# A change to a kernel

A Trainium2 kernel in raw Bass. Each change is traced through the code before it is run; then its result is given, and at the end why.

## The inputs

From the reference program:

~~~python
kernel_name = 'mk_seq_postln_d1_jaxref_r4_2d740a'
_drawn_inputs = setup_inputs
def setup_inputs(seed: int=0):
    np.random.seed(seed)
    _w = jnp.asarray
    def _L0_attn_setup():
        import jax, jax.numpy as jnp
        import numpy as np
        B, T, C = (2, 512, 512)
        NH, NKV, HD = (16, 8, 64)
        SOFTCAP = 50.0
        ROPE_BASE = 10000.0
        def _rotate_half(x):
            x1, x2 = (x[..., :x.shape[-1] // 2], x[..., x.shape[-1] // 2:])
            return jnp.concatenate((-x2, x1), axis=-1)
        def _rope_cos_sin(t, head_dim, dtype):
            inv_freq = 1.0 / ROPE_BASE ** (jnp.arange(0, head_dim, 2, dtype=jnp.int32).astype(jnp.float32) / head_dim)
            pos = jnp.arange(t, dtype=jnp.float32)
            freqs = pos[:, None] * inv_freq[None, :]
            emb = jnp.concatenate((freqs, freqs), axis=-1)
            return (jnp.cos(emb).astype(dtype)[None, None], jnp.sin(emb).astype(dtype)[None, None])
        key = jax.random.key(seed)
        ks = jax.random.split(key, 5)
        s = 0.02
        return {'X': jax.random.normal(ks[0], (B, T, C), dtype=jnp.float32), 'Wq': jax.random.normal(ks[1], (C, NH * HD), dtype=jnp.float32) * s, 'Wk': jax.random.normal(ks[2], (C, NKV * HD), dtype=jnp.float32) * s, 'Wv': jax.random.normal(ks[3], (C, NKV * HD), dtype=jnp.float32) * s, 'Wo': jax.random.normal(ks[4], (NH * HD, C), dtype=jnp.float32) * s}
    _L0_attn_in = _L0_attn_setup()
    def _L0_ffn_setup():
        import jax, jax.numpy as jnp
        import numpy as np
        EPS = 1e-07
        def per_token_quant_int8(x, eps=EPS):
            absmax = jnp.max(jnp.abs(x), axis=-1, keepdims=True)
            scale = jnp.maximum(absmax, eps) / 127.0
            q = jnp.clip(jnp.round(x / scale), -128, 127).astype(jnp.int8)
            return (q, scale)
        key = jax.random.key(seed)
        k1, k2, k3, k4 = jax.random.split(key, 4)
        B, S, IN, OUT = (4, 1024, 512, 512)
        x = jax.random.normal(k1, (B, S, IN), dtype=jnp.float32)
        weight = jax.random.randint(k2, (OUT, IN), -127, 128, dtype=jnp.int32).astype(jnp.int8)
        w_scale = jax.random.uniform(k3, (OUT, 1), dtype=jnp.float32) * 0.01 + 0.0001
        bias = jax.random.normal(k4, (OUT,), dtype=jnp.float32)
        return {'x': x, 'weight': weight, 'w_scale': w_scale, 'bias': bias}
    _L0_ffn_in = _L0_ffn_setup()
    _d = {'L0_attn_X': _L0_attn_in['X'], 'L0_attn_Wq': _L0_attn_in['Wq'], 'L0_attn_Wk': _L0_attn_in['Wk'], 'L0_attn_Wv': _L0_attn_in['Wv'], 'L0_attn_Wo': _L0_attn_in['Wo'], 'L0_ffn_weight': _L0_ffn_in['weight'], 'L0_ffn_w_scale': _L0_ffn_in['w_scale'], 'L0_ffn_bias': _L0_ffn_in['bias']}
    _x0 = _d['L0_attn_X']
    _d['L0_attn_X'] = jax.random.normal(jax.random.fold_in(jax.random.key(seed), 1), (4, 1024, 512), dtype=_x0.dtype)
    del _x0
    return _d
def setup_inputs(seed=0):
    import zlib
    import numpy as np
    out = dict(_drawn_inputs(seed))
    spreads = {}
    factors = {'L0_attn_Wq': 8.0, 'L0_attn_Wk': 8.0}
    for name, (base, spread) in spreads.items():
        noise = np.random.default_rng([zlib.crc32(name.encode()), seed]).standard_normal(out[name].shape)
        drawn = base * np.exp(spread * noise) if base else spread * noise
        out[name] = jnp.asarray(drawn.astype(out[name].dtype))
    for name, factor in factors.items():
        out[name] = (out[name] * factor).astype(out[name].dtype)
    return out
~~~

## The kernel

This version passes the check below. Parts that the changes do not touch are left out, as marked.

~~~python
from contextlib import ExitStack
import numpy as np
import concourse.bass as bass
from concourse import mybir
ALU = mybir.AluOpType
ACT = mybir.ActivationFunctionType
F32 = mybir.dt.float32
F32R = mybir.dt.float32r
BF16 = mybir.dt.bfloat16
F16 = mybir.dt.float16
I8 = mybir.dt.int8
I32 = mybir.dt.int32
AX_X = mybir.AxisListType.X
P = 128
NH, NKV, HD = 16, 8, 64
SOFTCAP = 50.0
SCORE_SCALE = 256.0 ** -0.5
ROPE_BASE = 10000.0
QUANT_EPS, LN_EPS = 1e-7, 1e-5
ROUND = 12582912.0
# ... lines 21 to 31 stand in the diff
    rope_sin: bass.AP,
    out: bass.AP,
):
    B, T, C = X.shape
    NT = T // P
    KC = C // P
    REP = NH // NKV
    KO = NH * HD // P
    QKV = (REP + 2) * HD
    NQK = REP + 1
    VW = HD + 1
    QT = NT // 2
    assert (T, C, REP, HD, KC) == (1024, 512, 2, 64, 4)
    SCORE_TILES = [[(0, 0)], [(0, 1), (0, 7)], [(0, 2), (0, 6)], [(0, 3), (0, 5)], [(0, 4), (1, 4)],
                   [(1, 0)], [(1, 1), (1, 7)], [(1, 2), (1, 6)], [(1, 3), (1, 5)]]
    NS = len(SCORE_TILES)
# ... lines 48 to 53 stand in the diff
        for head, kt in SCORE_TILES[s]:
            n = T - kt * P
            found.append((head, kt, col, n))
            col += n
# ... lines 58 to 81 stand in the diff
        sin = sb("sin", [P, NT, HD])
        ident = sb("ident", [P, P])
        ident16 = sb("ident16", [P, P], BF16)
        w_scale = sb("w_scale", [P, C])
        bias = sb("bias", [P, C])
        rot = sb("rot", [P, 2, NQK * HD])
        rot_sin = sb("rot_sin", [P, NQK * HD])
        x_in = sb("x_in", [P, XRING, C])
        z = sb("z", [P, 2, C])
        q16 = sb("q16", [P, C], BF16)
        q16T = sb("q16T", [P, KC, P], BF16)
        f16 = sb("f16", [P, C], F16)
        recip = sb("recip", [P, 2, QT, 1])
        stats = sb("stats", [P, 2, 6])
        mv = sb("mv", [P, 2, 2])
        veps = sb("veps", [P, 2])
        rstd = sb("rstd", [P, 2])
        shift = sb("shift", [P, 2])
        minus_half = sb("minus_half", [P, 1])
        eps = sb("eps", [P, 1])
        amax = sb("amax", [P, 2])
        in_scale = sb("in_scale", [P, 4])
        inv_scale = sb("inv_scale", [P, 1])
        blocks = probs[:, :, :].rearrange("p a (h c) -> p (a h) c", h=2)
        x1 = blocks[:, 0:2, :]
        ffn = blocks[:, 2:2 + FRING, :]
        q_big = blocks[:, 5, :]
        ps = ctx.enter_context(nc.psum_tensor("ps", [P, 8, 512], F32))
        S_BANK, PV_BANK, PROJ_BANK, TR_BANK = 0, 4, 6, 7
        scores = ps[:, 0:4, :].rearrange("p (a h) c -> p a (h c)", a=2)
        pv = ps[:, PV_BANK:PV_BANK + 2, 0:QT * VW].rearrange("p a (q e) -> p a q e", e=VW)
# ... lines 113 to 119 stand in the diff
        wo_raw = sem("wo_raw")
# ... lines 121 to 138 stand in the diff
        rot_mul = sem("rot_mul")
        proj_read = sem("proj_read")
        rotated = sem("rotated")
# ... lines 142 to 144 left out
        scored = sem("scored")
        capped = sem("capped")
# ... lines 147 to 153 left out
        yT_lo = sem("yT_lo")
        o_done = sem("o_done")
        x1_done = sem("x1_done")
# ... lines 157 to 180 left out
        def rows_upto(b, t):
            return b * NT + (t + 1)
        def x1_upto(b, t):
            return rows_upto(b, t) + 1
# ... lines 185 to 189 left out
        def pairs_upto(b, j, t):
            return b * (NKV * NT) + (j * NT + t + 1)
        def splits_upto(b, j, t):
            return b * (NKV * NT // 2) + (j * NT + t + 1) // 2
        def scores_upto(b, g):
            return b * (NKV * NS) + (g + 1)
        def pv_upto(b, g, head=1):
            j, s = divmod(g, NS)
            n = s + 1 + (s > MIXED or (s == MIXED and head == 1))
# ... lines 199 to 208 stand in the diff
            return (j + 2, 0) if k == NS - 1 and j + 2 < NKV else None
        def turn_in(j, k):
            return (j + 1, k - 1) if j + 1 < NKV and k >= 2 and k % 2 == 0 else None
        def pv_in(j, k):
            if k < 2:
# ... lines 214 to 271 stand in the diff
                         Wo.rearrange("(k p) n -> p k n", p=P)).then_inc(wo_raw, 16)
            sp.wait_ge(wo_hi_done, 1)
            sp.dma_start(wo_scratch[:, 0:KO * C], flat_y[:, KO * C:2 * KO * C]).then_inc(wo_stored, 16)
# ... lines 275 to 320 stand in the diff
                mm.then_inc(qk_turned, 1)
            def score(b, j, s):
                g = j * NS + s
                if s == 0:
                    pe.wait_ge(qk_ready, splits_upto(b, j, NT - 1))
                if g >= 2:
                    pe.wait_ge(capped, scores_upto(b, g - 2))
                for head, kt, col, n in strips(s):
                    keys = slice(kt * P, (kt + 1) * P)
                    done = 0
                    while done < n:
# ... lines 332 to 334 left out
                        for part in (0, 1):
                            mm = nc.tensor.matmul(scores[:, g % 2, c:c + w], qkT[:, j % 2, 2 + part, keys],
                                                  qkT[:, j % 2, head, q0:q0 + w], start=(part == 0), stop=(part == 1))
                        done += w
                mm.then_inc(scored, 1)
            def weigh(b, j, s, only):
                g = j * NS + s
                pe.wait_ge(masked, scores_upto(b, g))
# ... lines 343 to 347 left out
                if s == 0:
                    pe.wait_ge(proj_read, pairs_upto(b, j, NT - 1))
                for head, kt, col, n in strips(s):
                    if only is not None and head != only:
                        continue
                    for q in range(kt, NT):
                        c = col + (q - kt) * P
                        bank = q // QT
# ... lines 356 to 359 left out
                        mm = nc.tensor.matmul(pv[:, bank, q % QT, :], probs[:, g % PRING, c:c + P],
                                              v[:, j % 2, kt, :], start=start, stop=True, skip_group_check=True)
                mm.then_inc(pv_done, 1)
            def turn_y(b, t):
                if t == 0:
                    pe.wait_ge(head_out, heads_upto(b, NKV - 1, 1))
                if t >= 2:
                    pe.wait_ge(yT_lo, rows_upto(b, t - 2))
                for k in range(KO):
                    mm = nc.tensor.transpose(scores[:, t % 2, k * P:(k + 1) * P],
# ... lines 370 to 384 stand in the diff
                pe.wait_ge(q_done, rows_upto(b, t))
                for k in range(KC):
                    mm = nc.tensor.transpose(q16_ps[:, k * P:(k + 1) * P], q16[:, k * P:(k + 1) * P], ident16[:, :])
# ... lines 388 to 405 stand in the diff
                for j in range(NKV):
                    for k in range(NS):
                        before, behind = pv_in(j, k)
                        for at in before:
                            weigh(b, *at)
                        if at := turn_in(j, k):
                            turn_qk(b, *at)
                        score(b, j, k)
                        if at := proj_in(j, k):
                            project(b, *at)
                        for at in behind:
                            weigh(b, *at)
                weigh(b, NKV - 1, NS - 2, None)
                weigh(b, NKV - 1, NS - 1, None)
            def row_phase(b):
                turn_y(b, 0)
                for t in range(NT):
                    if t + 1 < NT:
                        turn_y(b, t + 1)
                    if t >= 2:
                        turn_q(b, t - 2)
                    project_out(b, t, 0)
# ... lines 428 to 438 stand in the diff
                next_rows_steps(first_pair, tail, b + 1, b)
            attention(B - 1)
            row_phase(B - 1)
            next_rows_steps(first_pair, tail, None, B - 1)
        @block.scalar
        def _(act):
            for k in range(KC):
                act.wait_ge(w_loaded[k], 48)
                for raw, c0, c1 in ((raw_q, 0, REP * HD), (raw_k, REP * HD, NQK * HD), (raw_v, NQK * HD, QKV)):
                    cp = nc.scalar.activation(w_split[:, 0, k, :, c0:c1],
# ... lines 449 to 465 stand in the diff
                for n, dst, src, part in ((0, 0, 0, 0), (1, 0, HD, 0), (2, 0, 0, 1), (2, HD, 0, 1)):
                    cp = nc.scalar.activation(
                        qkT[dst:dst + HD, j % 2, n, rows].rearrange("p (i c) -> p i c", i=2),
                        turned_qk[src:src + HD, :, part, :], ACT.Copy)
                cp.then_inc(qk_hi, 1)
            def cap(b, g):
                act.wait_ge(scored, scores_upto(b, g))
                if g >= PRING:
                    act.wait_ge(pv_done, pv_upto(b, g - PRING))
                nc.scalar.activation(probs[:, g % PRING, :], scores[:, g % 2, :], ACT.Tanh,
                                     scale=SCORE_SCALE / SOFTCAP).then_inc(capped, 1)
            def exponent(b, g):
                act.wait_ge(capped, scores_upto(b, g))
                nc.scalar.activation(probs[:, g % PRING, :], probs[:, g % PRING, :], ACT.Exp,
# ... lines 480 to 486 stand in the diff
                act.wait_ge(shift1, rows_upto(b, t))
                if t >= 2:
                    act.wait_ge(x2_done, rows_upto(b, t - 2))
                nc.scalar.activation(z[:, t % 2, :], x1[:, t % 2, :], ACT.Identity, bias=shift[:, 0:1],
                                     scale=rstd[:, 0:1]).then_inc(z_done, 1)
            def norm2(b, t):
# ... lines 493 to 495 left out
            def store(b, t):
                act.wait_ge(normed, rows_upto(b, t))
                act.dma_start(out_rows[b, t], ffn[:, t % FRING, :]).then_inc(out_stored[t % FRING], 16)
            def keep_q(b, t):
# ... lines 500 to 510 stand in the diff
                    for k in range(NS):
                        g = j * NS + k
# ... lines 513 to 518 stand in the diff
            def row_phase(b):
                split_y(b, 0)
                for t in range(NT):
                    if t + 1 < NT:
                        split_y(b, t + 1)
                    if t >= 4:
                        store(b, t - 4)
                    if t >= 2:
                        keep_q(b, t - 2)
                    if t >= 1:
# ... lines 529 to 554 stand in the diff
                    sub = nc.vector.tensor_tensor(
# ... lines 556 to 578 stand in the diff
                cos_t = cos[:, t, :].unsqueeze(1).unsqueeze(1).broadcast_to([P, NQK, 2, HD // 2])
                sin_t = sin[:, t, :].rearrange("p (s d) -> p s d", s=2).unsqueeze(1).broadcast_to(
                    [P, NQK, 2, HD // 2])
                turned = rot[:, t % 2, :].rearrange("p (h s d) -> p h s d", h=NQK, s=2)
                if (j, t) != (0, 0):
                    dve.wait_ge(rotated, pairs_upto(b, j, t - 1))
                nc.vector.tensor_tensor(rot_sin[:, :].rearrange("p (h s d) -> p h s d", h=NQK, s=2), swapped,
                                        sin_t, ALU.mult)
# ... lines 587 to 593 stand in the diff
            def split_qk(b, j, t):
                dve.wait_ge(qk_hi, splits_upto(b, j, t))
                rows = slice((t - 1) * P, (t + 1) * P)
                for n, hi, dst, src, part in ((0, 0, HD, 0, 0), (1, 1, HD, HD, 0), (3, 2, 0, 0, 1), (3, 2, HD, 0, 1)):
                    sub = nc.vector.tensor_tensor(
                        qkT[dst:dst + HD, j % 2, n, rows].rearrange("p (i c) -> p i c", i=2),
                        turned_qk[src:src + HD, :, part, :],
                        qkT[0:HD, j % 2, hi, rows].rearrange("p (i c) -> p i c", i=2).bitcast(F32), ALU.subtract)
                sub.then_inc(qk_ready, 1)
            def finish_head(b, j, head):
                dve.wait_ge(pv_done, pv_upto(b, j * NS + (MIXED if head == 0 else NS - 1), head))
                if (j, head) != (0, 0):
                    dve.wait_ge(head_out, heads_upto(b, j, head - 1))
                nc.vector.reciprocal(recip[:, :, :, :], pv[:, :, :, HD:VW]).then_inc(recip_done, 1)
                dve.wait_ge(recip_done, heads_upto(b, j, head))
                h = j * REP + head
                nc.vector.tensor_tensor(
                    y[:, :, h * HD:(h + 1) * HD].rearrange("p (a q) d -> p a q d", a=2), pv[:, :, :, 0:HD],
# ... lines 612 to 626 stand in the diff
                    dve.wait_ge(shift1, rows_upto(b, t - 1))
                nc.vector.bn_stats(stats[:, 0, :], x1[:, t % 2, :]).then_inc(stat1, 1)
                dve.wait_ge(stat1, rows_upto(b, t))
# ... lines 630 to 635 left out
            def quantise(b, t):
# ... lines 637 to 654 left out
                nc.vector.tensor_scalar(q16[:, :], q_big, ROUND, None, ALU.subtract).then_inc(q_done, 1)
            def rescale(b, t):
# ... lines 657 to 662 left out
            def stats2(b, t):
# ... lines 664 to 666 left out
                nc.vector.bn_stats(stats[:, 1, :], ffn[:, t % FRING, :]).then_inc(stat2, 1)
                dve.wait_ge(stat2, rows_upto(b, t))
                dve.sem_inc(wait_passed, 1)
# ... lines 670 to 684 stand in the diff
                            finish_head(b, j, 0)
                        if at := turn_in(j, k):
# ... lines 687 to 692 stand in the diff
            def row_phase(b):
                split_y(b, 0)
                for t in range(NT):
# ... lines 696 to 699 left out
                    if t >= 1:
                        quantise(b, t - 1)
                    if t >= 3:
                        stats2(b, t - 3)
                    if t >= 2:
                        rescale(b, t - 2)
# ... lines 706 to 720 stand in the diff
        def _(pool):
            nc.gpsimd.memset(minus_half[:, :], -0.5).then_inc(const_zero, 1)
            nc.gpsimd.memset(eps[:, :], LN_EPS).then_inc(const_zero, 1)
            nc.gpsimd.memset(ident[:, :], 0.0).then_inc(const_zero, 1)
            nc.gpsimd.memset(ident16[:, :], 0.0).then_inc(const_zero, 1)
            pool.wait_ge(const_zero, 4)
            for i in (ident, ident16):
                nc.gpsimd.affine_select(out=i[:, :], in_=i[:, :], compare_op=ALU.not_equal, fill=1.0, base=0,
                                        pattern=[[-1, P]], channel_multiplier=1).then_inc(const_made, 1)
            def mask(b, g):
                pool.wait_ge(exped, scores_upto(b, g))
                pool.sem_inc(wait_passed, 1)
                found = strips(g % NS)
                view = probs[:, g % PRING, 0:P]
                step = found[1][2] if len(found) > 1 else P
                diag = bass.AP(tensor=view.tensor, offset=view.offset,
                               ap=[[PRING * T, P], [step, len(found)], [1, P]])
                nc.gpsimd.affine_select(out=diag, in_=diag, compare_op=ALU.is_ge, fill=0.0, base=0,
# ... lines 739 to 748 left out
            def residual2(b, t):
                pool.wait_ge(scaled, 1 + rows_upto(b, t))
                if t >= 1:
                    pool.wait_ge(x2_done, rows_upto(b, t - 1))
                nc.gpsimd.tensor_tensor(f16[:, :], ffn[:, t % FRING, :], bias[:, :], ALU.add).then_inc(biased, 1)
# ... lines 754 to 761 stand in the diff
                for t in range(NT + 3):
                    if 0 <= t - 1 < NT:
                        inverse_std(b, t - 1, 0, mv1, veps1, rstd1, z_done)
# ... lines 765 to 768 left out
_INS = ["L0_attn_X", "L0_attn_Wq", "L0_attn_Wk", "L0_attn_Wv", "L0_attn_Wo", "L0_ffn_weight",
        "L0_ffn_w_scale", "L0_ffn_bias"]
def rope_tables(T):
    inv_freq = (1.0 / np.float32(ROPE_BASE) ** (np.arange(0, HD, 2, dtype=np.float32) / np.float32(HD))
                ).astype(np.float32)
    angle = (np.arange(T, dtype=np.float32)[:, None] * inv_freq[None, :]).astype(np.float32)
    sine = np.sin(angle).astype(np.float32)
    return np.cos(angle).astype(np.float32), np.concatenate([-sine, sine], axis=1)
def kernel(**inputs):
    import concourse.bacc as bacc
# ... lines 779 to 786 stand in the diff
    result = nc.dram_tensor("result", (B, T, C), F32, kind="ExternalOutput").ap()
    attention_block(nc, *args, result)
    r = run_bass_kernel_spmd(nc, [arrays], core_ids=[0])
    return r.results[0]["result"]
~~~

## The check

Each version is built for the chip and then run in the instruction-level simulator with its race detector on. The run must end, and the outputs must be finite and agree with the reference within bounds. A version can fail by a data race, a semaphore race, a deadlock, NaN or inf, wrong values, a read of memory that it has not written, or a refusal by the build. The simulator fills memory that was never written with NaN and refuses most reads of bytes that still belong to an earlier tile.

## Change 1, to the kernel above

~~~diff
--- before.py
+++ after.py
@@ -21,11 +21,12 @@
 def attention_block(
     nc: bass.Bass,
     X: bass.AP,
+    X_T: bass.AP,
     Wq: bass.AP,
     Wk: bass.AP,
     Wv: bass.AP,
     Wo: bass.AP,
-    ffn_weight: bass.AP,
+    ffn_weight_T: bass.AP,
     ffn_w_scale: bass.AP,
     ffn_bias: bass.AP,
     rope_cos: bass.AP,
@@ -48,6 +49,8 @@
     MIXED = 4
     PRING = 3
     XRING = 3
+    XU = 4
+    XW = T // XU
     FRING = 3
     def strips(s):
         col, found = 0, []
@@ -58,24 +61,30 @@
         return found
     wo_scratch = nc.dram_tensor("wo_split", [P, 2 * KO * C], F32, kind="Internal").ap()
     x_rows = X.rearrange("b (t p) c -> b t p c", p=P)
+    x_cols = X_T.rearrange("b (k p) (u c) -> b u p k c", p=P, c=XW)
     out_rows = out.rearrange("b (t p) c -> b t p c", p=P)
     with ExitStack() as ctx:
+        place = {}
         def sb(name, shape, dt=F32):
+            place[name] = nc.sbuf_base
             return ctx.enter_context(nc.sbuf_tensor(name, shape, dt))
+        def over(name, base, shape, dt, skip=0):
+            return nc.alloc_sbuf_tensor_at(name, shape, dt, offset=place[base] + skip)
         def sem(name):
             return ctx.enter_context(nc.semaphore(name))
         w_split = sb("w_split", [P, 2, KC, NKV, QKV], F32R)
-        xw = sb("xw", [P, 2 * KC * T], F32R)
-        xT = xw[:, :].rearrange("p (s k t) -> p s k t", s=2, k=KC)
-        wo = xw[:, :].rearrange("p (s k n) -> p s k n", s=2, k=KO)
+        xT = sb("xT", [P, 2, KC, T], F32R)
+        x_raw = over("x_raw", "xT", [P, KC, T], F32, skip=4 * KC * T)
         y = sb("y", [P, NT, NH * HD])
         qkT = sb("qkT", [P, 2, 4, T], F32R)
-        yT = qkT[:, :, :, :].rearrange("p a b t -> p a (b t)").rearrange(
-            "p a (s k n) -> p a s k n", a=2, s=2, n=P)[:, :, :, 0:KO, :]
+        wo = over("wo", "qkT", [P, 2, KO, C], F32R)
         flat_y = y[:, :, :].rearrange("p a c -> p (a c)")
         raw_q, raw_k, raw_v = (flat_y[:, c0 * KC * HD:(c0 + n) * KC * HD].rearrange("p (k c) -> p k c", k=KC)
                                for c0, n in ((0, NH), (NH, NKV), (NH + NKV, NKV)))
         v = sb("v", [P, 2, NT, VW])
+        even_y_hi = sb("even_y_hi", [P, KO, P], F32R)
+        odd_y_hi = over("odd_y_hi", "v", [P, KO, P], F32R)
+        y_lows = over("y_lows", "y", [P, NT, KO, P], F32R)
         probs = sb("probs", [P, PRING, T])
         ffn_wT = sb("ffn_wT", [P, KC, C], BF16)
         cos = sb("cos", [P, NT, HD // 2])
@@ -113,7 +122,6 @@
         turned_qk = ps[:, TR_BANK, :].rearrange("p (i n c) -> p i n c", i=2, n=2)
         q16_ps = ps[:, PV_BANK, 0:C // 2].bitcast(BF16)
         ffn_ps = ps[:, PV_BANK + 1, :]
-        ffn_turn_ps = ps[:, PV_BANK:PV_BANK + 2, :].bitcast(BF16).rearrange("p a (h c) -> p (a h) c", h=2)
         w_loaded = [sem(f"w_loaded{k}") for k in range(KC)]
         w_hi_done = sem("w_hi_done")
         w_lo_done = sem("w_lo_done")
@@ -121,18 +129,18 @@
         wo_hi_done = sem("wo_hi_done")
         wo_lo_done = sem("wo_lo_done")
         wo_stored = sem("wo_stored")
-        wo_loaded = sem("wo_loaded")
+        wo_hi_loaded = sem("wo_hi_loaded")
+        wo_lo_loaded = sem("wo_lo_loaded")
+        ones_set = sem("ones_set")
         ffn_loaded = sem("ffn_loaded")
         ffn_cast = sem("ffn_cast")
-        ffn_turned = sem("ffn_turned")
-        ffn_ready = sem("ffn_ready")
         const_loaded = sem("const_loaded")
         scales_loaded = sem("scales_loaded")
         const_zero = sem("const_zero")
         const_made = sem("const_made")
+        xT_loaded = [sem(f"xT_loaded{u}") for u in range(XU)]
         x_loaded = [sem(f"x_loaded{s}") for s in range(XRING)]
         out_stored = [sem(f"out_stored{s}") for s in range(FRING)]
-        xT_turned = sem("xT_turned")
         xT_hi = sem("xT_hi")
         xT_lo = sem("xT_lo")
         projected = sem("projected")
@@ -199,10 +207,17 @@
             return b * (NKV * (NS + 1)) + (j * (NS + 1) + n)
         def heads_upto(b, j, head):
             return b * NH + (j * REP + head + 1)
-        def x_arrived(eng, b, phase, t):
-            s = x_slot(phase, t)
-            per_seq = sum(x_slot(ph, i) == s for ph in (0, 1) for i in range(NT))
-            eng.wait_ge(x_loaded[s], b * (16 * per_seq) + 16 * x_loads(phase, t))
+        def x_arrived(eng, b, t):
+            s = t % XRING
+            eng.wait_ge(x_loaded[s], b * (16 * len(range(s, NT, XRING))) + 16 * (t // XRING + 1))
+        def parts_upto(b, u):
+            return b * XU + (u + 1)
+        def proj_bank(j, t):
+            return t % 4 if j == 0 else PROJ_BANK
+        def y_hi(t):
+            return odd_y_hi[:, :, :] if t % 2 else even_y_hi[:, :, :]
+        def y_lo(t):
+            return y_lows[:, t, :, :]
         def proj_in(j, k):
             if k < NT - 1:
                 return (j + 1, k + 1) if j + 1 < NKV else None
@@ -214,58 +229,57 @@
                 return [], [(j - 1, NS - 2 + k, None)] if j > 0 else []
             s = k - 2
             return ([(j, s, 0)], [(j, s, 1)]) if s == MIXED else ([], [(j, s, None)])
+        def split_in(j, k):
+            return k - 2 if j == NKV - 1 and 0 <= k - 2 < XU else None
         def next_rows_steps(work, tail, b, after):
-            for u in range(NT + 3):
+            for u in range(NT + 2):
                 if b is not None:
                     work(b, u)
                 if after is not None:
                     for step, t in tail.get(u, []):
                         step(after, t)
-        def x_slot(phase, t):
-            return (t + 2 * (1 - phase)) % XRING
-        def x_loads(phase, t):
-            s = x_slot(phase, t)
-            before = sum(x_slot(0, i) == s for i in range(NT if phase else t + 1))
-            return before + (sum(x_slot(1, i) == s for i in range(t + 1)) if phase else 0)
         block = ctx.enter_context(nc.Block())
         @block.sync
         def _(sp):
-            def load_x(b, phase, t):
-                sp.dma_start(x_in[:, x_slot(phase, t), :], x_rows[b, t]).then_inc(x_loaded[x_slot(phase, t)], 16)
-            def load_turned(b, first=0):
-                for t in range(first, NT):
-                    if t >= XRING:
-                        sp.wait_ge(xT_turned, rows_upto(b, t - XRING))
-                    else:
-                        sp.wait_ge(x1_done, x1_upto(b - 1, NT - XRING + t))
-                    load_x(b, 0, t)
-            def load_residual(b):
+            def load_x(b, t):
+                sp.dma_start(x_in[:, t % XRING, :], x_rows[b, t]).then_inc(x_loaded[t % XRING], 16)
+            def load_x_turned(b, u):
+                sp.dma_start(x_raw[:, :, u * XW:(u + 1) * XW], x_cols[b, u]
+                             ).then_inc(xT_loaded[u], 16)
+            def loads(b, more):
+                for t in range(XRING):
+                    sp.wait_ge(x1_done, x1_upto(b - 1, NT - 1))
+                    load_x(b, t)
+                if more:
+                    sp.wait_ge(projected, pairs_upto(b, NKV - 1, NT - 1))
+                    for u in range(XU):
+                        load_x_turned(b + 1, u)
                 sp.wait_ge(wo_stored, 32)
-                sp.wait_ge(projected, pairs_upto(b, NKV - 1, NT - 1))
-                sp.dma_start(xw[:, :].bitcast(F32), wo_scratch).then_inc(wo_loaded, 16)
-                for t in range(NT):
-                    if t >= XRING:
-                        sp.wait_ge(x1_done, x1_upto(b, t - XRING))
-                    else:
-                        sp.wait_ge(xT_turned, rows_upto(b, NT - 1))
-                    load_x(b, 1, t)
+                sp.wait_ge(scored, scores_upto(b, (NKV - 1) * NS - 1))
+                sp.dma_start(wo[:, 0, :, :].rearrange("p k n -> p (k n)").bitcast(F32),
+                             wo_scratch[:, 0:KO * C]).then_inc(wo_hi_loaded, 16)
+                sp.wait_ge(scored, scores_upto(b, NKV * NS - 1))
+                sp.dma_start(wo[:, 1, :, :].rearrange("p k n -> p (k n)").bitcast(F32),
+                             wo_scratch[:, KO * C:2 * KO * C]).then_inc(wo_lo_loaded, 16)
+                for t in range(XRING, NT):
+                    sp.wait_ge(x1_done, x1_upto(b, t - XRING))
+                    load_x(b, t)
             sp.sem_inc(x1_done, 1)
             sp.sem_inc(scaled, 1)
-            load_x(0, 0, 0)
+            load_x_turned(0, 0)
             for k in range(KC):
                 rows = slice(k * P, (k + 1) * P)
                 for raw, src in ((raw_q, Wq), (raw_k, Wk), (raw_v, Wv)):
                     sp.dma_start(raw[:, k, :], src[rows, :]).then_inc(w_loaded[k], 16)
-                if 1 + k < XRING:
-                    load_x(0, 0, 1 + k)
+            for u in range(1, XU):
+                load_x_turned(0, u)
             sp.dma_start(cos[:, :, :], rope_cos.rearrange("(t p) c -> p t c", p=P)).then_inc(const_loaded, 16)
             sp.dma_start(sin[:, :, :], rope_sin.rearrange("(t p) c -> p t c", p=P)).then_inc(const_loaded, 16)
             sp.dma_start(probs[:, 0, :].bitcast(I32)[:, 0:KC * C // 4].rearrange("p (k c) -> p k c", k=KC),
-                         ffn_weight.rearrange("(k p) c -> p k c", p=P)).then_inc(ffn_loaded, 16)
+                         ffn_weight_T.rearrange("(k p) c -> p k c", p=P)).then_inc(ffn_loaded, 16)
             sp.dma_start(w_scale[:, :], ffn_w_scale.rearrange("n a -> (a n)").partition_broadcast(P)
                          ).then_inc(scales_loaded, 16)
             sp.dma_start(bias[:, :], ffn_bias.partition_broadcast(P)).then_inc(scales_loaded, 16)
-            load_turned(0, XRING)
             sp.wait_ge(w_hi_done, KC)
             sp.wait_ge(w_lo_done, KC)
             sp.dma_start(flat_y[:, 0:KO * C].rearrange("p (k n) -> p k n", k=KO),
@@ -275,46 +289,35 @@
             sp.wait_ge(wo_lo_done, 1)
             sp.dma_start(wo_scratch[:, KO * C:2 * KO * C], flat_y[:, 0:KO * C]).then_inc(wo_stored, 16)
             with sp.Fori(0, B - 1) as b:
-                load_residual(b)
-                load_turned(b + 1)
-            load_residual(B - 1)
+                loads(b, True)
+            loads(B - 1, False)
         @block.tensor
         def _(pe):
-            def turn_ffn_weight():
-                pe.wait_ge(ffn_cast, 1)
-                w16 = probs[:, 1, :].bitcast(BF16).rearrange("p (k c) -> p k c", k=KC)
-                for ki in range(KC):
-                    for ko in range(KC):
-                        mm = nc.tensor.transpose(ffn_turn_ps[:, ki, ko * P:(ko + 1) * P],
-                                                 w16[:, ko, ki * P:(ki + 1) * P], ident16[:, :])
-                mm.then_inc(ffn_turned, 1)
-            def turn_x(b, t):
-                x_arrived(pe, b, 0, t)
-                if t >= 4:
-                    pe.wait_ge(xT_lo, rows_upto(b, t - 4))
-                for k in range(KC):
-                    mm = nc.tensor.transpose(ps[:, t % 4, k * P:(k + 1) * P],
-                                             x_in[:, x_slot(0, t), k * P:(k + 1) * P], ident[:, :])
-                mm.then_inc(xT_turned, 1)
             def project(b, j, t):
                 if j == 0:
-                    pe.wait_ge(xT_lo, rows_upto(b, t))
+                    pe.wait_ge(xT_lo, parts_upto(b, t * P // XW))
                     if t == 0:
-                        pe.wait_ge(x1_done, x1_upto(b - 1, NT - 1))
                         if isinstance(b, int) and b == 0:
                             pe.wait_ge(w_lo_done, KC)
-                if (j, t) != (0, 0):
+                        else:
+                            pe.wait_ge(yT_lo, rows_upto(b - 1, NT - 1))
+                    if t >= 4:
+                        pe.wait_ge(proj_read, pairs_upto(b, 0, t - 4))
+                else:
                     pe.wait_ge(proj_read, pairs_upto(b, j, t - 1))
                 rows = slice(t * P, (t + 1) * P)
                 for k in range(KC):
                     for a, w in ((0, 0), (0, 1), (1, 0)):
-                        mm = nc.tensor.matmul(ps[:, PROJ_BANK, 0:QKV], xT[:, a, k, rows], w_split[:, w, k, j, :],
+                        mm = nc.tensor.matmul(ps[:, proj_bank(j, t), 0:QKV], xT[:, a, k, rows],
+                                              w_split[:, w, k, j, :],
                                               start=(k == 0 and a == w == 0), stop=(k == KC - 1 and a == 1))
                 mm.then_inc(projected, 1)
             def turn_qk(b, j, t):
                 pe.wait_ge(rotated, pairs_upto(b, j, t))
                 if (j, t) != (0, 1):
                     pe.wait_ge(qk_ready, splits_upto(b, j, t - 2))
+                else:
+                    pe.wait_ge(x1_done, x1_upto(b - 1, NT - 1))
                 for i in range(2):
                     nc.tensor.transpose(turned_qk[:, i, 0, :], rot[:, i, 0:REP * HD], ident[:, :])
                     mm = nc.tensor.transpose(turned_qk[0:HD, i, 1, :], rot[:, i, REP * HD:NQK * HD], ident[:, :])
@@ -370,15 +373,19 @@
                                              y[:, t, k * P:(k + 1) * P], ident[:, :])
                 mm.then_inc(yT_turned, 1)
             def project_out(b, t, half):
-                pe.wait_ge(yT_lo, rows_upto(b, t))
+                bank = ps[:, PROJ_BANK + t % 2, :]
+                products = [(k, a, w) for k in range(KO) for a, w in ((0, 0), (0, 1), (1, 0))]
                 if t == 0:
-                    pe.wait_ge(wo_loaded, b * 16 + 16)
-                if t >= 2:
-                    pe.wait_ge(x1_done, x1_upto(b, t - 2))
-                for k in range(half * KO // 2, (half + 1) * KO // 2):
-                    for a, w in ((0, 0), (0, 1), (1, 0)):
-                        mm = nc.tensor.matmul(ps[:, PROJ_BANK + t % 2, :], yT[:, t % 2, a, k, :], wo[:, w, k, :],
-                                              start=(k == 0 and a == w == 0), stop=(k == KO - 1 and a == 1))
+                    products.sort(key=lambda p: p[2])
+                    pe.wait_ge(wo_lo_loaded if half else wo_hi_loaded, b * 16 + 16)
+                cut = (2 * KO if t == 0 else 3 * KO // 2)
+                if half == 0:
+                    pe.wait_ge(yT_lo, rows_upto(b, t))
+                    if t >= 2:
+                        pe.wait_ge(x1_done, x1_upto(b, t - 2))
+                for n, (k, a, w) in list(enumerate(products))[cut if half else 0:None if half else cut]:
+                    mm = nc.tensor.matmul(bank, (y_lo(t) if a else y_hi(t))[:, k, :], wo[:, w, k, :],
+                                          start=(n == 0), stop=(n == 3 * KO - 1))
                 if half:
                     mm.then_inc(o_done, 1)
             def turn_q(b, t):
@@ -388,18 +395,18 @@
                 mm.then_inc(q_turned, 1)
             def linear(b, t):
                 pe.wait_ge(qT_ready, rows_upto(b, t))
+                if t == 0:
+                    pe.wait_ge(ffn_cast, 1)
                 if t >= 1:
                     pe.wait_ge(scaled, 1 + rows_upto(b, t - 1))
                 for k in range(KC):
                     mm = nc.tensor.matmul(ffn_ps, q16T[:, k, :], ffn_wT[:, k, :], start=(k == 0), stop=(k == KC - 1))
                 mm.then_inc(acc_done, 1)
             def first_pair(b, u):
+                if u >= 3 and u % 2 == 1:
+                    turn_qk(b, 0, u - 2)
                 if u < NT:
-                    turn_x(b, u)
-                if u >= 4 and u % 2 == 0:
-                    turn_qk(b, 0, u - 3)
-                if 1 <= u <= NT:
-                    project(b, 0, u - 1)
+                    project(b, 0, u)
                 if u == NT + 1:
                     project(b, 1, 0)
             def attention(b):
@@ -428,11 +435,9 @@
                     if t >= 2:
                         linear(b, t - 2)
                     project_out(b, t, 1)
-            tail = {1: [(turn_q, NT - 2)], 3: [(linear, NT - 2)], 5: [(turn_q, NT - 1)], 7: [(linear, NT - 1)]}
-            pe.wait_ge(const_made, 4)
+            tail = {0: [(turn_q, NT - 2)], 2: [(linear, NT - 2)], 5: [(turn_q, NT - 1)], 7: [(linear, NT - 1)]}
+            pe.wait_ge(const_made, 2)
             next_rows_steps(first_pair, tail, 0, None)
-            turn_ffn_weight()
-            pe.wait_ge(ffn_ready, 1)
             with pe.Fori(0, B - 1) as b:
                 attention(b)
                 row_phase(b)
@@ -449,17 +454,15 @@
                                               raw[:, k, :].rearrange("p (j c) -> p j c", j=NKV), ACT.Copy)
                 cp.then_inc(w_hi_done, 1)
             def prepare_late():
-                act.wait_ge(ffn_turned, 1)
-                nc.scalar.activation(ffn_wT[:, :, :], ffn_turn_ps, ACT.Copy).then_inc(ffn_ready, 1)
+                act.wait_ge(ffn_cast, 1)
                 act.wait_ge(wo_raw, 16)
                 act.wait_ge(w_lo_done, KC)
                 nc.scalar.activation(flat_y[:, KO * C:2 * KO * C].bitcast(F32R), flat_y[:, 0:KO * C],
                                      ACT.Copy).then_inc(wo_hi_done, 1)
-            def split_x(b, t):
-                act.wait_ge(xT_turned, rows_upto(b, t))
-                nc.scalar.activation(xT[:, 0, :, t * P:(t + 1) * P],
-                                     ps[:, t % 4, :].rearrange("p (k n) -> p k n", k=KC),
-                                     ACT.Copy).then_inc(xT_hi, 1)
+            def split_x(b, u):
+                act.wait_ge(xT_loaded[u], b * 16 + 16)
+                cols = slice(u * XW, (u + 1) * XW)
+                nc.scalar.activation(xT[:, 0, :, cols], x_raw[:, :, cols], ACT.Copy).then_inc(xT_hi, 1)
             def round_qk(b, j, t):
                 act.wait_ge(qk_turned, splits_upto(b, j, t))
                 rows = slice((t - 1) * P, (t + 1) * P)
@@ -480,7 +483,7 @@
                                      scale=SOFTCAP).then_inc(exped, 1)
             def split_y(b, t):
                 act.wait_ge(yT_turned, rows_upto(b, t))
-                nc.scalar.activation(yT[:, t % 2, 0, :, :],
+                nc.scalar.activation(y_hi(t),
                                      scores[:, t % 2, :].rearrange("p (k n) -> p k n", k=KO),
                                      ACT.Copy).then_inc(yT_hi, 1)
             def norm1(b, t):
@@ -500,11 +503,9 @@
                 act.wait_ge(q_turned, rows_upto(b, t))
                 nc.scalar.activation(q16T[:, :, :].rearrange("p k n -> p (k n)"), q16_ps, ACT.Copy).then_inc(qT_ready, 1)
             def first_pair(b, u):
-                if u < NT:
-                    split_x(b, u)
-                if u >= 4 and u % 2 == 0:
-                    round_qk(b, 0, u - 3)
-            def attention(b):
+                if u >= 3 and u % 2 == 1:
+                    round_qk(b, 0, u - 2)
+            def attention(b, more):
                 for s in range(FRING):
                     act.wait_ge(out_stored[s], stores_upto(b, s - FRING))
                 for j in range(NKV):
@@ -513,6 +514,8 @@
                         if at := turn_in(j, k):
                             round_qk(b, *at)
                         cap(b, g)
+                        if more and (u := split_in(j, k)) is not None:
+                            split_x(b + 1, u)
                         if g >= 1:
                             exponent(b, g - 1)
                 exponent(b, NKV * NS - 1)
@@ -529,26 +532,26 @@
                         norm1(b, t - 1)
                     if t >= 3:
                         norm2(b, t - 3)
-            tail = {0: [(store, NT - 4)], 1: [(keep_q, NT - 2)], 2: [(norm1, NT - 1), (norm2, NT - 3)],
-                    4: [(store, NT - 3)], 5: [(keep_q, NT - 1)], 6: [(norm2, NT - 2)], 8: [(store, NT - 2)],
-                    NT + 2: [(norm2, NT - 1), (store, NT - 1)]}
+            tail = {0: [(store, NT - 4), (keep_q, NT - 2)], 1: [(norm1, NT - 1), (norm2, NT - 3)],
+                    3: [(store, NT - 3)], 5: [(keep_q, NT - 1), (norm2, NT - 2)], 7: [(store, NT - 2)],
+                    NT + 1: [(norm2, NT - 1), (store, NT - 1)]}
             for s in range(FRING):
                 act.sem_inc(out_stored[s], 16)
+            for u in range(XU):
+                split_x(0, u)
             next_rows_steps(first_pair, tail, 0, None)
             prepare_late()
             with act.Fori(0, B - 1) as b:
-                attention(b)
+                attention(b, True)
                 row_phase(b)
                 next_rows_steps(first_pair, tail, b + 1, b)
-            attention(B - 1)
+            attention(B - 1, False)
             row_phase(B - 1)
             next_rows_steps(first_pair, tail, None, B - 1)
             for s in range(FRING):
                 act.wait_ge(out_stored[s], stores_upto(B, s - FRING))
         @block.vector
         def _(dve):
-            for par in range(2):
-                nc.vector.memset(v[:, par, :, HD:VW], 1.0).then_inc(const_made, 1)
             for k in range(KC):
                 dve.wait_ge(w_hi_done, k + 1)
                 for raw, c0, c1 in ((raw_q, 0, REP * HD), (raw_k, REP * HD, NQK * HD), (raw_v, NQK * HD, QKV)):
@@ -556,23 +559,26 @@
                         w_split[:, 1, k, :, c0:c1], raw[:, k, :].rearrange("p (j c) -> p j c", j=NKV),
                         w_split[:, 0, k, :, c0:c1].bitcast(F32), ALU.subtract)
                 sub.then_inc(w_lo_done, 1)
-            dve.wait_ge(const_loaded, 32)
             def prepare_late():
                 dve.wait_ge(wo_hi_done, 1)
                 nc.vector.tensor_tensor(flat_y[:, 0:KO * C].bitcast(F32R), flat_y[:, 0:KO * C],
                                         flat_y[:, KO * C:2 * KO * C], ALU.subtract).then_inc(wo_lo_done, 1)
                 dve.wait_ge(scales_loaded, 32)
                 dve.wait_ge(wo_stored, 32)
-            def split_x(b, t):
-                dve.wait_ge(xT_hi, rows_upto(b, t))
-                x_hi = xT[:, 0, :, t * P:(t + 1) * P].bitcast(F32)
-                nc.vector.tensor_tensor(xT[:, 1, :, t * P:(t + 1) * P],
-                                        ps[:, t % 4, :].rearrange("p (k n) -> p k n", k=KC), x_hi,
-                                        ALU.subtract).then_inc(xT_lo, 1)
+            def split_x(b, u):
+                dve.wait_ge(xT_hi, parts_upto(b, u))
+                cols = slice(u * XW, (u + 1) * XW)
+                nc.vector.tensor_tensor(xT[:, 1, :, cols], x_raw[:, :, cols],
+                                        xT[:, 0, :, cols].bitcast(F32), ALU.subtract).then_inc(xT_lo, 1)
+            def set_ones(b):
+                if not (isinstance(b, int) and b == 0):
+                    dve.wait_ge(o_done, rows_upto(b - 1, NT - 1))
+                nc.vector.memset(v[:, :, :, HD:VW], 1.0).then_inc(ones_set, 1)
             def rope(b, j, t):
                 n = j * NT + t
                 dve.wait_ge(projected, pairs_upto(b, j, t))
-                whole = ps[:, PROJ_BANK, 0:NQK * HD]
+                bank = ps[:, proj_bank(j, t), :]
+                whole = bank[:, 0:NQK * HD]
                 halves = whole.rearrange("p (h s d) -> p h s d", h=NQK, s=2)
                 swapped = bass.AP(tensor=whole.tensor, offset=whole.offset + HD // 2,
                                   ap=[[8 * 512, P], [HD, NQK], [-(HD // 2), 2], [1, HD // 2]])
@@ -587,7 +593,7 @@
                 if n >= 2:
                     dve.wait_ge(qk_turned, splits_upto(b, 0, n - 2 + (t + 1) % 2))
                 nc.vector.tensor_tensor(turned, halves, cos_t, ALU.mult).then_inc(rot_mul, 1)
-                nc.vector.tensor_copy(v[:, j % 2, t, 0:HD], ps[:, PROJ_BANK, NQK * HD:QKV]).then_inc(proj_read, 1)
+                nc.vector.tensor_copy(v[:, j % 2, t, 0:HD], bank[:, NQK * HD:QKV]).then_inc(proj_read, 1)
                 dve.wait_ge(rot_mul, pairs_upto(b, j, t))
                 nc.vector.tensor_tensor(rot[:, t % 2, :], rot[:, t % 2, :], rot_sin[:, :],
                                         ALU.add).then_inc(rotated, 1)
@@ -612,15 +618,14 @@
                     recip[:, :, :, :].broadcast_to([P, 2, QT, HD]), ALU.mult).then_inc(head_out, 1)
             def split_y(b, t):
                 dve.wait_ge(yT_hi, rows_upto(b, t))
-                nc.vector.tensor_tensor(yT[:, t % 2, 1, :, :],
-                                        scores[:, t % 2, :].rearrange("p (k n) -> p k n", k=KO),
-                                        yT[:, t % 2, 0, :, :].bitcast(F32), ALU.subtract).then_inc(yT_lo, 1)
+                nc.vector.tensor_tensor(y_lo(t), scores[:, t % 2, :].rearrange("p (k n) -> p k n", k=KO),
+                                        y_hi(t).bitcast(F32), ALU.subtract).then_inc(yT_lo, 1)
             def residual1(b, t):
                 dve.wait_ge(o_done, rows_upto(b, t))
-                x_arrived(dve, b, 1, t)
+                x_arrived(dve, b, t)
                 if t >= 2:
                     dve.wait_ge(z_done, rows_upto(b, t - 2))
-                nc.vector.tensor_tensor(x1[:, t % 2, :], ps[:, PROJ_BANK + t % 2, :], x_in[:, x_slot(1, t), :],
+                nc.vector.tensor_tensor(x1[:, t % 2, :], ps[:, PROJ_BANK + t % 2, :], x_in[:, t % XRING, :],
                                         ALU.add).then_inc(x1_done, 1)
                 dve.wait_ge(x1_done, x1_upto(b, t))
                 if t >= 1:
@@ -670,15 +675,15 @@
                 nc.vector.bn_aggr(mv[:, 1, :], stats[:, 1, :]).then_inc(mv2, 1)
                 shift_by(b, t, 1, rstd2, shift2)
             def first_pair(b, u):
+                if u == 0:
+                    set_ones(b)
                 if u < NT:
-                    split_x(b, u)
-                if 1 <= u <= NT:
-                    rope(b, 0, u - 1)
-                if u >= 4 and u % 2 == 0:
-                    split_qk(b, 0, u - 3)
+                    rope(b, 0, u)
+                if u >= 3 and u % 2 == 1:
+                    split_qk(b, 0, u - 2)
                 if u == NT + 1:
                     rope(b, 1, 0)
-            def attention(b):
+            def attention(b, more):
                 for j in range(NKV):
                     for k in range(NS):
                         if k == MIXED + 2:
@@ -687,6 +692,8 @@
                             split_qk(b, *at)
                         if at := proj_in(j, k):
                             rope(b, *at)
+                        if more and (u := split_in(j, k)) is not None:
+                            split_x(b + 1, u)
                         if k == 1 and j > 0:
                             finish_head(b, j - 1, 1)
                 finish_head(b, NKV - 1, 1)
@@ -706,15 +713,18 @@
                     residual1(b, t)
             def shift_last(b, t):
                 shift_by(b, t, 0, rstd1, shift1)
-            tail = {1: [(shift_last, NT - 1)], 2: [(stats2, NT - 3), (quantise, NT - 1)], 4: [(rescale, NT - 2)],
-                    6: [(stats2, NT - 2)], 7: [(rescale, NT - 1)], NT + 2: [(stats2, NT - 1)]}
+            tail = {0: [(shift_last, NT - 1), (stats2, NT - 3)], 1: [(rescale, NT - 2)], 2: [(quantise, NT - 1)],
+                    4: [(stats2, NT - 2)], 6: [(rescale, NT - 1)], NT + 1: [(stats2, NT - 1)]}
+            for u in range(XU):
+                split_x(0, u)
+            dve.wait_ge(const_loaded, 32)
             next_rows_steps(first_pair, tail, 0, None)
             prepare_late()
             with dve.Fori(0, B - 1) as b:
-                attention(b)
+                attention(b, True)
                 row_phase(b)
                 next_rows_steps(first_pair, tail, b + 1, b)
-            attention(B - 1)
+            attention(B - 1, False)
             row_phase(B - 1)
             next_rows_steps(first_pair, tail, None, B - 1)
         @block.gpsimd
@@ -754,8 +764,8 @@
                 pool.wait_ge(biased, rows_upto(b, t))
                 nc.gpsimd.tensor_tensor(ffn[:, t % FRING, :], f16[:, :], z[:, t % 2, :], ALU.add).then_inc(x2_done, 1)
             pool.wait_ge(ffn_loaded, 16)
-            nc.gpsimd.tensor_copy(probs[:, 1, :].bitcast(BF16), probs[:, 0, :].bitcast(I8)[:, 0:KC * C]
-                                  ).then_inc(ffn_cast, 1)
+            nc.gpsimd.tensor_copy(ffn_wT[:, :, :].rearrange("p k c -> p (k c)"),
+                                  probs[:, 0, :].bitcast(I8)[:, 0:KC * C]).then_inc(ffn_cast, 1)
             with pool.Fori(0, B) as b:
                 for g in range(NKV * NS):
                     mask(b, g)
@@ -779,8 +789,11 @@
     from concourse.bass_utils import run_bass_kernel_spmd
     nc = bacc.Bacc("TRN2", target_bir_lowering=False, num_devices=1)
     arrays = {name: np.ascontiguousarray(inputs[name]) for name in _INS}
-    arrays["L0_ffn_weight"] = arrays["L0_ffn_weight"].view(np.int32)
-    B, T, C = arrays["L0_attn_X"].shape
+    arrays["L0_ffn_weight"] = np.ascontiguousarray(arrays["L0_ffn_weight"].T).view(np.int32)
+    arrays = {"X": arrays.pop("L0_attn_X"), **arrays}
+    arrays = {"X": arrays.pop("X"), "X_T": None, **arrays}
+    arrays["X_T"] = np.ascontiguousarray(arrays["X"].transpose(0, 2, 1))
+    B, T, C = arrays["X"].shape
     arrays["rope_cos"], arrays["rope_sin"] = rope_tables(T)
     args = [nc.dram_tensor(name, a.shape, mybir.dt.from_np(a.dtype), kind="ExternalInput").ap()
             for name, a in arrays.items()]
~~~

### Trace

1. Hunks in order.
   - Signature: `X_T` and `ffn_weight_T` are new inputs.
   - Constants: `XU=4`, `XW=256`.
   - SBUF: `x_raw` lies over the low half of `xT`, `wo` over `qkT`, `odd_y_hi` over `v`, `y_lows` over `y`; `even_y_hi` is new.
   - Semaphores: `wo_loaded` is split in two, `ones_set` and `xT_loaded[4]` are added, and the turn semaphores go.
   - Helpers: `x_arrived`, `proj_bank`, `split_in`, and a tail of NT+2 steps.
   - SP: new load order.
   - PE: no x or ffn turning; `project` uses banks 0..3 for j=0; `project_out` products are reordered.
   - ACT and DVE: `split_x` works from SBUF, and `set_ones` is added.
   - Pool casts straight into `ffn_wT`. The host makes the transposes.

2. Space, bytes per partition. `w_split` 65536; `xT`, `y`, `qkT` 3×32768, giving 163840. `v` 4160, `even_y_hi` 4096, `probs` 12288, `ffn_wT` 4096 give 188480. `cos`, `sin` 3072, identities 768, `w_scale` and `bias` 4096 give 196416. `rot` and `rot_sin` 2304, `x_in` 6144, `z` 4096, `q16`, `q16T`, `f16` 3072 give 212032. Eleven small tensors rounded up to 32 add about 384: 212416. The Trainium skill's SBUF page gives 224 KiB less 16 KiB = 212992. It fits, with a few hundred bytes left.

3. Overlay sizes. `wo` is 2·8·512·4 = 32768 = `qkT`. `odd_y_hi` is 4096 of the 4160 in `v`. `y_lows` is 32768 = `y`, row for row. `x_raw` skips 4·4·1024 = 16384, exactly the low half. `place[name] = nc.sbuf_base` is taken before each allocation; every predecessor of these bases is a multiple of 32 bytes, so the recorded base is the tensor's own.

4. x path. Does a load overwrite `xT` in use? `sp.wait_ge(projected, pairs_upto(b, NKV - 1, NT - 1))` precedes `load_x_turned(b + 1, u)`, and pair 7 is projected during j=6. ACT waits `xT_loaded[u]` at b·16+16, one DMA per sequence per semaphore: 16, 32, 48, 64. DVE waits `xT_hi`, then subtracts in place, each element at its own address. PE waits `parts_upto(b, t*P//XW)`: t=0,1 take 1, t=2 takes 2, t=7 takes 4. The next load follows every consumer.

5. Could that load deadlock? SP first waits for the previous sequence's last `x1_done`, then for `projected`, reached before j=7. ACT and DVE want it at j=7, k=2..5. No SP wait before it depends on those splits, so no cycle.

6. `wo` over `qkT`. The high half covers parity 0 and is loaded at `scores_upto(b, 7*9-1)` = 72b+63, when pair 6 is fully scored; pair 7 uses parity 1. The low half waits for 72b+72. Can the next sequence's `round_qk` overwrite `wo` in use? `turn_qk` at (0,1) waits `x1_upto(b - 1, NT - 1)`, which follows the last `o_done`; ACT and DVE write only after `qk_turned`. For b=0 that wait is for 1, given by SP.

7. `project_out`. At t=0 the sort gives 16 products with w=0, then 8 with w=1; cut=16 matches the two loads. Otherwise cut=12. start is at n=0 and stop at n=23, one group in bank 6 or 7, with nothing else in that bank between halves. `wo_hi_loaded` and `wo_lo_loaded` are at 16b+16.

8. `y_hi` has one buffer per parity. Does `split_y(t+1)` overwrite what `project_out(t-1)` reads? PE issues `turn_y(t+1)` after both halves of t-1, matmuls complete in order, and ACT waits `yT_turned`. DVE's read of t-1 is covered by `yT_lo` at t-2 inside `turn_y`. `y_lows[t]` overwrites row t only after its transpose; `finish_head` of the next sequence follows DVE's wait on all `o_done`.

9. `v` and ones. `odd_y_hi` destroys ones and values. Its first ACT write follows `turn_y(b,1)`, after all PV matmuls on PE. `set_ones` waits `o_done` at rows 8b, writes column 64 of both parities, then `rope` fills 0:64. No one waits on `ones_set`. Does PE see the ones? `weigh` waits `proj_read`, incremented by a later DVE instruction; the Trainium skill's PSUM page gives VectorE a strict FIFO queue and increments on completion. The initial `const_made` of 2 matches the two Pool selects now left.

10. PSUM for j=0. Projections t=0..3 enter banks 0..3 after `yT_lo` of the last old row, hence after ACT and DVE reads of `scores`. t=4..7 wait `proj_read` of t-4. Does `score(b,0,0)` meet a late read? `project(b,1,0)`, earlier on PE, waits `proj_read` at 64b+8. Bank 6 was released by the `x1_done` wait, bank 7 likewise.

11. Tail order. PE: u0 project 0, `turn_q(6)`; u2 project 2, `linear(6)`; u3 `turn_qk(1)`; u5 `turn_qk(3)`, `turn_q(7)`; u7 `turn_qk(5)`, `linear(7)`; u9 `turn_qk(7)`, project(1,0). DVE `rope(2)` wants splits 1, from PE u3, which needs only `rotated` of t=1. `rope(4)` wants splits 2 from PE u5, needing DVE u3. `rope(6)` wants 3 from u7, needing DVE u5. `rope(1,0)` wants 4 from PE u9, needing `rotated` of 7.

12. LN chain. DVE: `shift_last(7)`, `stats2(5)`, `rescale(6)`, `quantise(7)`, `stats2(6)`, `rescale(7)`, `stats2(7)`. The row phase has `stats2(t-3)` before `rescale(t-2)`, the same relative order. ACT: store 4, keep 6, norm1 7, norm2 5, store 5, keep 7, norm2 6, store 6, norm2 7, store 7. `norm1(7)` needs `shift_last(7)` from DVE u0; `quantise(7)` comes at u2; `rescale(6)` needs PE u2, reached without DVE u2. Keys end at 9 = NT+1, inside `range(NT+2)`. The Pool's inner waits are partly left out; the printed order shows no cycle.

13. `x_in`. Slots 0, 1, 2 get 3, 3, 2 loads per sequence, matching `len(range(s, NT, XRING))`. Loads 0..2 wait for the prior sequence's end, t≥3 for `x1_done` of t-3.

14. FFN weight. Transposed int8 viewed as int32 is [512,128]; the load yields [p, k, out], so `ffn_wT[:, k, :]` has the input on partitions. Pool touches only SBUF. ACT waits `ffn_cast` before `cap` rewrites `probs`, and PE waits it before `linear`. Banks 4 and 5 are free for `weigh`: `score` waited `qk_ready` of t=7, which follows `rescale(7)` on DVE.

15. Host order X, X_T, Wq … matches the signature, and `rope_cos`, `rope_sin` follow. The riskiest new access is `odd_y_hi` over `v` with the ones rewritten each sequence; `dve.wait_ge(o_done, rows_upto(b - 1, NT - 1))` closes it. The thin space margin and the overlapping allocations are the remaining doubt. The forecast is a pass.

Verdict before the run: it passes the check (chance of passing: 85 in 100).

### Result

The version passed the check.

## Why change 1 passed

A near version failed with a data race:

~~~text
RaceCondition: Single-core race (core 0)
WRITE(probs) without proper synchronization with prior op READ(probs) which is Pool instruction #12, but this WRITE is only synchronized with Pool instructions through #11.
Prior Instruction I-9843 :  PL TensorCopy wait:S[ffn_loaded]>=16 out=[dt.bfloat16@ffn_wT_set:[[2048, 128], [1, 2048]]] in=[dt.int8@probs_set:[[12288, 128], [1, 2048]]]  update:S[ffn_cast]++1
Current Instruction I-5787 : ACT Activation wait:S[scored]>=R[Activation_tmp_5784] out=[dt.float32@probs_set:[[3072, 128], [1, 1024]]] in=[dt.float32@ps_set:[[4096, 128], [1, 1024]], 0, 0.00125, 0] func=ActivationFunctionType.Tanh  update:S[capped]++1
~~~

From that version to this one:

~~~diff
--- before.py
+++ after.py
@@ -455,4 +455,5 @@
                 cp.then_inc(w_hi_done, 1)
             def prepare_late():
+                act.wait_ge(ffn_cast, 1)
                 act.wait_ge(wo_raw, 16)
                 act.wait_ge(w_lo_done, KC)
~~~

The weakest place is the staging of the FFN weight. Its int8 bytes land in `probs[:, 0, :]`, Pool casts them into `ffn_wT`, and ACT's `cap` writes its tanh results to `probs[:, g % PRING, :]`, which is slot 0 at g=0.

In the old kernel ACT waited for `ffn_turned`. PE signalled that only after its own wait on `ffn_cast`, so the cast was ordered before `cap`. The change removes the turning and that chain with it. PE's new wait for `ffn_cast` stands in `linear`, in the row phase, too late for the first `cap`. The remaining order is `act.wait_ge(ffn_cast, 1)` in `prepare_late`, ahead of `attention`.

The near version lacks exactly that line. Its message names the pair: Pool TensorCopy I-9843 reading `probs` with `ffn_cast++1`, and ACT Tanh I-5787 writing `probs`, synchronised with Pool only through #11 while the cast is #12. The Tanh is likely `cap` at g=0, the first to write slot 0. The rule, that a write needs a wait covering an earlier read by another engine, comes from the message; the architecture page agrees that engines synchronise only through semaphores.

The trace in hindsight. Step 14 decided it: "ACT waits `ffn_cast` before `cap` rewrites `probs`" is the line the near version lacks, although the trace gave it one clause and ranked `odd_y_hi` over `v` as riskier. No step's conclusion proves false, but two clauses are too narrow. In step 4, `proj_in(5, 8)` gives `(7, 0)`, so pair 7's first tile is projected in j=5 and only the rest in j=6. In step 11, `turn_qk` at (0, 1) waits for `x1_done` as well as `rotated`, as step 6 says. Recounted: 212416 bytes against about 208 KiB leaves a few hundred; the `wo` loads wait for 72b+63 and 72b+72; `rope` 2, 4, 6 and (1,0) need splits 1, 2, 3 and 4. The pass settles the doubts about space and the overlaid allocations for build and simulator. Step 12 rested partly on left-out Pool waits, and the pass shows no deadlock there. Step 9's use of queue order for the ones is accepted by the checker; no chip run is shown (not run).

To carry over. When a change removes a stage that stood between a cast and the reuse of its staging buffer, list the engines that later write that buffer and find for each a wait that covers the cast's read. A wait by the consumer of the cast's output on another engine does not serve unless a semaphore chain carries it to the writer before the write, as `ffn_turned` did in the old kernel.
